# Final phase reworked: x reloaded straight into the working batches and normalised in place, gathers interleaved with base sums, and part of the ln_g multiply moved to GpSimd

A Trainium2 kernel in raw Bass, reviewed for correctness before it was run.

## The reference

~~~python
import numpy as np
import jax
import jax.numpy as jnp
def _softmax(x, axis=-1):
    return jax.nn.softmax(x, axis=axis)
def _gelu(x):
    return jax.nn.gelu(x, approximate=True)
def _silu(x):
    return jax.nn.silu(x)
def _sigmoid(x):
    return jax.nn.sigmoid(x)
def _layernorm(x, axis=-1, eps=1e-05):
    m = jnp.mean(x, axis=axis, keepdims=True)
    v = jnp.var(x, axis=axis, keepdims=True)
    return (x - m) / jnp.sqrt(v + eps)
def _scatter_add(tgt, idx, src, axis=0):
    return tgt.at[idx].add(src)
def _segment_sum(src, seg, n):
    return jax.ops.segment_sum(src, seg, n)
kernel_name = 'mk_prb_d1_jaxref_r8_9cd6d6'
def setup_inputs(seed: int=0):
    np.random.seed(seed)
    _w = jnp.asarray
    def _L0_attn_setup():
        import jax, jax.numpy as jnp
        import numpy as np
        D_MODEL = 128
        HIDDEN = 256
        D_STATE = 16
        KERN = 3
        BATCH = 2
        SEQ = 256
        def _layernorm(x, g, b, eps=1e-05):
            m = jnp.mean(x, axis=-1, keepdims=True)
            v = jnp.var(x, axis=-1, keepdims=True)
            return (x - m) * jax.lax.rsqrt(v + eps) * g + b
        key = jax.random.key(seed)
        ks = jax.random.split(key, 10)
        w_scale = 0.02
        return {'x': jax.random.normal(ks[0], (BATCH, SEQ, D_MODEL), jnp.float32), 'W_x': jax.random.normal(ks[1], (HIDDEN, D_MODEL), jnp.float32) * w_scale, 'b_x': jnp.zeros((HIDDEN,), jnp.float32), 'W_g': jax.random.normal(ks[2], (HIDDEN, D_MODEL), jnp.float32) * w_scale, 'b_g': jnp.zeros((HIDDEN,), jnp.float32), 'conv_w': jax.random.normal(ks[3], (HIDDEN, 1, KERN), jnp.float32) * 0.3, 'conv_b': jnp.zeros((HIDDEN,), jnp.float32), 'A_raw': jax.random.normal(ks[4], (HIDDEN, D_STATE), jnp.float32), 'B_ssm': jax.random.normal(ks[5], (HIDDEN, D_STATE), jnp.float32), 'C_ssm': jax.random.normal(ks[6], (HIDDEN, D_STATE), jnp.float32), 'W_dt': jax.random.normal(ks[7], (HIDDEN, D_MODEL), jnp.float32) * w_scale, 'b_dt': jnp.zeros((HIDDEN,), jnp.float32), 'W_out': jax.random.normal(ks[8], (D_MODEL, HIDDEN), jnp.float32) * w_scale, 'b_out': jnp.zeros((D_MODEL,), jnp.float32), 'ln_g': jnp.ones((D_MODEL,), jnp.float32), 'ln_b': jnp.zeros((D_MODEL,), jnp.float32)}
    _L0_attn_in = _L0_attn_setup()
    def _L0_ffn_setup():
        import jax, jax.numpy as jnp
        import numpy as np
        HIDDEN = 128
        NUM_EXPERTS = 8
        TOP_K = 2
        B, S = (2, 256)
        key = jax.random.key(seed)
        k1, k2, k3, k4, k5 = jax.random.split(key, 5)
        d, dff, E = (HIDDEN, 4 * HIDDEN, NUM_EXPERTS)
        x = jax.random.normal(k1, (B, S, d), dtype=jnp.float32)
        W1 = jax.random.normal(k2, (E, d, dff), dtype=jnp.float32) * (1.0 / np.sqrt(d))
        b1 = jax.random.normal(k3, (E, dff), dtype=jnp.float32) * 0.01
        W2 = jax.random.normal(k4, (E, dff, d), dtype=jnp.float32) * (1.0 / np.sqrt(dff))
        b2 = jax.random.normal(k5, (E, d), dtype=jnp.float32) * 0.01
        return {'x': x, 'W1': W1, 'b1': b1, 'W2': W2, 'b2': b2}
    _L0_ffn_in = _L0_ffn_setup()
    _d = {'L0_attn_x': _L0_attn_in['x'], 'L0_attn_W_x': _L0_attn_in['W_x'], 'L0_attn_b_x': _L0_attn_in['b_x'], 'L0_attn_W_g': _L0_attn_in['W_g'], 'L0_attn_b_g': _L0_attn_in['b_g'], 'L0_attn_conv_w': _L0_attn_in['conv_w'], 'L0_attn_conv_b': _L0_attn_in['conv_b'], 'L0_attn_A_raw': _L0_attn_in['A_raw'], 'L0_attn_B_ssm': _L0_attn_in['B_ssm'], 'L0_attn_C_ssm': _L0_attn_in['C_ssm'], 'L0_attn_W_dt': _L0_attn_in['W_dt'], 'L0_attn_b_dt': _L0_attn_in['b_dt'], 'L0_attn_W_out': _L0_attn_in['W_out'], 'L0_attn_b_out': _L0_attn_in['b_out'], 'L0_attn_ln_g': _L0_attn_in['ln_g'], 'L0_attn_ln_b': _L0_attn_in['ln_b'], 'L0_ffn_W1': _L0_ffn_in['W1'], 'L0_ffn_b1': _L0_ffn_in['b1'], 'L0_ffn_W2': _L0_ffn_in['W2'], 'L0_ffn_b2': _L0_ffn_in['b2']}
    _x0 = _d['L0_attn_x']
    _d['L0_attn_x'] = jax.random.normal(jax.random.fold_in(jax.random.key(seed), 1), (32, 256, 128), dtype=_x0.dtype)
    del _x0
    return _d
def reference(L0_attn_x, L0_attn_W_x, L0_attn_b_x, L0_attn_W_g, L0_attn_b_g, L0_attn_conv_w, L0_attn_conv_b, L0_attn_A_raw, L0_attn_B_ssm, L0_attn_C_ssm, L0_attn_W_dt, L0_attn_b_dt, L0_attn_W_out, L0_attn_b_out, L0_attn_ln_g, L0_attn_ln_b, L0_ffn_W1, L0_ffn_b1, L0_ffn_W2, L0_ffn_b2):
    def _L0_attn_ref(x, W_x, b_x, W_g, b_g, conv_w, conv_b, A_raw, B_ssm, C_ssm, W_dt, b_dt, W_out, b_out, ln_g, ln_b):
        import jax, jax.numpy as jnp
        import numpy as np
        D_MODEL = 128
        HIDDEN = 256
        D_STATE = 16
        KERN = 3
        BATCH = 2
        SEQ = 256
        def _layernorm(x, g, b, eps=1e-05):
            m = jnp.mean(x, axis=-1, keepdims=True)
            v = jnp.var(x, axis=-1, keepdims=True)
            return (x - m) * jax.lax.rsqrt(v + eps) * g + b
        u = jnp.einsum('bld,hd->blh', x, W_x) + b_x
        g = jax.nn.sigmoid(jnp.einsum('bld,hd->blh', x, W_g) + b_g)
        pad = conv_w.shape[-1] // 2
        h = jax.lax.conv_general_dilated(jnp.transpose(u, (0, 2, 1)), conv_w, window_strides=(1,), padding=[(pad, pad)], feature_group_count=conv_w.shape[0], dimension_numbers=('NCH', 'OIH', 'NCH')) + conv_b[None, :, None]
        h = jnp.transpose(h, (0, 2, 1))
        u = u * g + h * (1.0 - g)
        dt = jax.nn.softplus(jnp.einsum('bld,hd->blh', x, W_dt) + b_dt).mean(axis=(0, 1))
        dt = jnp.clip(dt, 0.001, 2.0)
        A = -jax.nn.softplus(A_raw)
        A_d = jnp.exp(A * dt[:, None])
        B_d = (A_d - 1.0) / (A + 1e-06) * B_ssm
        Bsz, L, H = u.shape
        S = A_d.shape[1]
        def step(carry, u_t):
            new = A_d[None] * carry + B_d[None] * u_t[:, :, None]
            y_t = jnp.einsum('bhs,hs->bh', new, C_ssm)
            return (new, y_t)
        init = jnp.zeros((Bsz, H, S), dtype=u.dtype)
        _, ys = jax.lax.scan(step, init, jnp.transpose(u, (1, 0, 2)))
        y = jnp.transpose(ys, (1, 0, 2))
        out = jnp.einsum('blh,dh->bld', y, W_out) + b_out
        return _layernorm(x + out, ln_g, ln_b)
    def _L0_ffn_ref(x, W1, b1, W2, b2):
        import jax, jax.numpy as jnp
        import numpy as np
        HIDDEN = 128
        NUM_EXPERTS = 8
        TOP_K = 2
        B, S = (2, 256)
        Bm, Sm, d = x.shape
        E = W1.shape[0]
        x_flat = x.reshape(-1, d)
        h = jnp.mod(x_flat[:, :TOP_K].sum(axis=1).astype(jnp.int32), E)
        sel = jnp.stack([h, jnp.mod(h + 1, E)], axis=1)
        def step(acc, params):
            e, W1e, b1e, W2e, b2e = params
            w = jnp.any(sel == e, axis=1).astype(x.dtype) / TOP_K
            y = jnp.maximum(x_flat @ W1e + b1e, 0.0) @ W2e + b2e
            return (acc + w[:, None] * y, None)
        init = jnp.zeros_like(x_flat)
        out_flat, _ = jax.lax.scan(step, init, (jnp.arange(E), W1, b1, W2, b2))
        return out_flat.reshape(Bm, Sm, d)
    x = L0_attn_x
    xn = _layernorm(x, axis=-1)
    x = x + _L0_attn_ref(xn, L0_attn_W_x, L0_attn_b_x, L0_attn_W_g, L0_attn_b_g, L0_attn_conv_w, L0_attn_conv_b, L0_attn_A_raw, L0_attn_B_ssm, L0_attn_C_ssm, L0_attn_W_dt, L0_attn_b_dt, L0_attn_W_out, L0_attn_b_out, L0_attn_ln_g, L0_attn_ln_b) + _L0_ffn_ref(xn, L0_ffn_W1, L0_ffn_b1, L0_ffn_W2, L0_ffn_b2)
    return x
_drawn_inputs = setup_inputs
def setup_inputs(seed=0):
    import zlib
    import numpy as np
    out = dict(_drawn_inputs(seed))
    spreads = {'L0_attn_b_x': (0.0, 0.1),
     'L0_attn_b_g': (0.0, 0.8),
     'L0_attn_conv_b': (0.0, 0.1),
     'L0_attn_b_dt': (0.0, 2.0),
     'L0_attn_b_out': (0.0, 0.1),
     'L0_attn_ln_g': (1.0, 0.2),
     'L0_attn_ln_b': (0.0, 0.1)}
    factors = {'L0_attn_W_g': 5.976, 'L0_attn_W_dt': 64.0, 'L0_ffn_b1': 23.194, 'L0_ffn_b2': 8.0}
    for name, (base, spread) in spreads.items():
        noise = np.random.default_rng([zlib.crc32(name.encode()), seed]).standard_normal(out[name].shape)
        drawn = base * np.exp(spread * noise) if base else spread * noise
        out[name] = jnp.asarray(drawn.astype(out[name].dtype))
    for name, factor in factors.items():
        out[name] = (out[name] * factor).astype(out[name].dtype)
    return out
~~~

## The kernel before

This version passed the check below.

Parts that the change does not touch are left out, as marked.

~~~python
from contextlib import ExitStack
import numpy as np
import concourse.bass as bass
from concourse import mybir
ALU = mybir.AluOpType
ACT = mybir.ActivationFunctionType
AX_X = mybir.AxisListType.X
F32 = mybir.dt.float32
F32R = mybir.dt.float32r
BF16 = mybir.dt.bfloat16
I32 = mybir.dt.int32
U32 = mybir.dt.uint32
P = 128
Q = 32
NQ = P // Q
FT = 256
EPS = 1e-5
SOFT = 20.0
DT_MIN, DT_MAX = 0.001, 2.0
def ssm_moe_layer(nc, x, W_x, b_x, W_g, b_g, conv_w, conv_b, A_raw, B_ssm, C_ssm, W_dt, b_dt,
                  W_out, b_out, ln_g, ln_b, W1, b1, W2, b2, out):
    B, L, D = x.shape
    H, S = A_raw.shape
    E, _, DFF = W1.shape
    assert D == P and H % P == 0 and DFF % P == 0 and L % P == 0
    NTOK = B * L
    NT = NTOK // P
    HB = H // P
    KB = DFF // P
    NC = L // Q
    BC = B * NC
    CH = 512
    NCH = NTOK // CH
    TPC = CH // P
    NG = P // NQ
    NPAIR = HB * NG // 2
    PPB = NG // 2
    MAXT = (NTOK + E * (FT - 1)) // FT
    ROWS = (MAXT + 2) * FT
    QT = 4
    TQ = NT // QT
    TA_ = 11
    GB = 4
    NGATE = B // GB
    FH = FT // P
    AV = 2
    NYP = 8
    with ExitStack() as ctx:
        def sb(name, shape, dt=F32):
            return ctx.enter_context(nc.sbuf_tensor(name, shape, dt))
        def sem(name):
            return ctx.enter_context(nc.semaphore(name))
        xs_dram = nc.dram_tensor("sorted_tokens", [ROWS, D], F32).ap()
        ys_dram = nc.dram_tensor("sorted_outputs", [ROWS, D], F32).ap()
        RA = sb("RA", [P, NTOK])
        RB = sb("RB", [P, HB, NTOK])
        RC = sb("RC", [P, HB, NTOK])
        XN = RA[:, :].rearrange("p (t d) -> p t d", d=D)
        UT = [RA[:, :].rearrange("p (g c) -> p g c", g=NG), RC[:, 0, :].rearrange("p (g c) -> p g c", g=NG)]
        YT = [RC[:, 1, :], RA[:, :]]
        INTRA = RB[:, 0, :].rearrange("p (g m) -> p g m", m=P)
        NGRP = HB * NG
        INJ = RB[:, 1, 0:NGRP * NQ * S].rearrange("p (g m) -> p g m", m=NQ * S)
        READ = RB[:, 1, NGRP * NQ * S:NGRP * NQ * S + NPAIR * P].rearrange("p (r m) -> p r m", m=P)
        RR = sb("RR", [P, 7 * CH], F32R)
        xh = [RR[:, s * CH:(s + 1) * CH] for s in range(2)]
        xl = [RR[:, (2 + s) * CH:(3 + s) * CH] for s in range(2)]
        PW = RR[:, 4 * CH:4 * CH + 2 * 3 * HB * P].rearrange("p (v j m) -> p v j m", v=2, m=P)
        W1h = [RR[:, s * DFF:(s + 1) * DFF] for s in range(3)]
        W1l = [RR[:, (3 + s) * DFF:(4 + s) * DFF] for s in range(3)]
        XT = RR[:, 6 * DFF:6 * DFF + 2 * FT]
        XTF = sb("XTF", [P, FT])
        AR = sb("AR", [P, 11 * CH])
        xin = [AR[:, s * CH:(s + 1) * CH].rearrange("p (t d) -> p t d", d=D) for s in range(2)]
        mb = [AR[:, (2 + s) * CH:(3 + s) * CH] for s in range(2)]
        eb = [AR[:, (4 + s) * CH:(5 + s) * CH] for s in range(2)]
        junk = AR[:, 6 * CH:7 * CH]
        W2S = [AR[:, s * DFF:(s + 1) * DFF].rearrange("p (k d) -> p k d", k=KB) for s in range(3)]
        W1RAW = [AR[:, 3 * CH:4 * CH], AR[:, 9 * CH:10 * CH], AR[:, 10 * CH:11 * CH]]
        def raw_slot(k):
            return k + 1 if k < 2 else 0 if k == 2 else k % 3
        def raw_loads(k):
            return sum(raw_slot(j) == raw_slot(k) for j in range(k + 1))
        HID = [AR[:, (4 + 2 * n) * CH:(6 + 2 * n) * CH].rearrange("p (k t) -> p k t", k=KB) for n in range(2)]
        XSIN = AR[:, 8 * CH:8 * CH + FT].rearrange("p (h d) -> p h d", h=FH)
        YSB = AR[:, 8 * CH + FT:9 * CH].rearrange("p (h d) -> p h d", h=FH)
        TG = AR[:, 9 * CH:11 * CH]
        identity = sb("identity", [P, P])
        vrows = sb("vrows", [8 + E * KB, P])
        VC = sb("VC", [P, 8 + E * KB])
# ... lines 91 to 97 left out
        b2p = sb("b2p", [P, D])
        lng = sb("lng", [P, D])
        lnb = sb("lnb", [P, D])
        bo = sb("bo", [P, D])
# ... lines 102 to 115 left out
        mean = sb("mean", [P, NT])
        rstd = sb("rstd", [P, NT])
        nmr = sb("nmr", [P, NT])
        posi = sb("posi", [P, NT], U32)
        tsi = sb("tsi", [P, E + 1], I32)
        cmask = sb("cmask", [P, B * NC], BF16)
        A32 = sb("A32", [P, NPAIR])
        AP2 = sb("AP2", [P, 2, NPAIR])
        half4 = sb("half4", [P, 2, NQ])
        half = sb("half", [P, 2])
        jv = sb("jv", [P, Q + 1])
        jr = sb("jr", [P, Q])
        FST = [sb(f"FST{k}", [P, 8, 6]) for k in range(2)]
        fs = [[sb(f"fs{n}_{k}", [P, 8]) for n in range(5)] for k in range(3)]
        o = [0]
        def carve(region, n, dt=F32):
            a = region[:, o[0]:o[0] + n]
            o[0] += n
            return a if dt == F32 else a.bitcast(dt)
        RC1 = RC[:, 1, :]
        ZERO = carve(RC1, 10 * D)
        ST = carve(RC1, NT * 6).rearrange("p (t k) -> p t k", k=6)
        lt = [carve(RC1, NT) for _ in range(12)]
        ti = carve(RC1, NT, I32)
        OH = carve(RC1, E * NT // 2, BF16)
        PI = carve(RC1, E * NT)
        PA = carve(RC1, E * NT)
        ONE = carve(RC1, E * NT)
        ULT = carve(RC1, P // 2, BF16)
        ONEB = carve(RC1, P // 2, BF16)
# ... lines 146 to 149 left out
        WRAW = carve(RC1, (3 * HB + HB) * D).rearrange("p (j d) -> p j d", d=D)
        NS2 = HB * S * (Q + 1)
        o[0] = 0
        EX = carve(RC1, NS2).rearrange("p (b s j) -> p b s j", b=HB, s=S)
        ER = carve(RC1, HB * S * Q).rearrange("p (b s j) -> p b s j", b=HB, s=S)
        KP = carve(RC1, HB * (2 * Q - 1)).rearrange("p (b j) -> p b j", b=HB)
        TA = carve(RC1, HB * (Q + 1) * Q)
        TB = carve(RC1, HB * (Q + 1) * Q)
        D0 = [AR[:, n * BC:(n + 1) * BC] for n in range(2)]
        SX = [AR[:, (2 + n) * BC:(3 + n) * BC] for n in range(2)]
        TB8 = 8
        NB8 = NT // TB8
        TC = TB8 * D
        def batch(region, k):
            return region[:, k * TC:(k + 1) * TC].rearrange("p (t d) -> p t d", d=D)
        NAR = NB8 // 2
        GA = [batch(AR[:, 2 * CH:], n) for n in range(NAR)] + [batch(RB[:, 0, 0:NTOK // 2], n) for n in range(NB8 - NAR)]
        INJ0, INJ1 = RB[:, 1, 0:NTOK // 4], RB[:, 1, NTOK // 4:NTOK // 2]
        READ0, READ1 = RB[:, 1, NTOK // 2:3 * NTOK // 4], RB[:, 1, 3 * NTOK // 4:NTOK]
        VV = [batch(INJ0, 0), batch(INJ0, 1), batch(INJ1, 0), batch(INJ1, 1), batch(AR, 0)]
        VV += [batch(RC[:, 0, :], n) for n in range(3)]
        XR = [batch(READ0, 0), batch(READ0, 1)] + [batch(RB[:, 0, NTOK // 2:], n) for n in range(4)]
        XR += [batch(READ1, 0), batch(READ1, 1)]
        assert NB8 == 8 and NG * P == NTOK // 2 and NG * NQ * S == NTOK // 4 and PPB * P == NTOK // 4
        PS = ctx.enter_context(nc.psum_tensor("PS", [P, 8, 512], F32))
        ps = [PS[:, n, :] for n in range(8)]
        s_x = [sem(f"x_loaded_{q}") for q in range(QT)]
        s_small = sem("small_loaded")
        s_wraw = sem("weights_loaded")
        s_const = sem("pool_constants")
        s_dve = sem("vector_chain")
        s_act = sem("scalar_chain")
        s_lnv = sem("variance_ready")
        s_lny = sem("rstd_estimate_ready")
        s_nmr = sem("scales_ready")
        s_nrm = sem("xn_quarter_ready_vector")
        s_nra = sem("xn_quarter_ready_scalar")
        s_wsh = sem("w1_high_ready")
        s_step = sem("pool_steps")
        s_step2 = sem("vector_steps")
        s_fg = sem("last_scaled")
        s_fp = sem("last_part_normalised_vector")
        s_actl = sem("last_log_ready")
        s_wt = sem("weights_transposed")
# ... lines 194 to 219 left out
        s_jv = sem("iotas_ready")
        s_mat = sem("matrices_ready")
        s_w1 = [sem(f"w1_loaded_{s}") for s in range(3)]
        s_w2 = [sem(f"w2_loaded_{s}") for s in range(3)]
        s_ws = sem("w1_split")
        s_b2 = sem("b2_pair_ready")
        s_xs = sem("sorted_tile_loaded")
        s_tt = sem("sorted_tile_transposed")
        s_xtr = sem("sorted_tile_in_place")
        s_xlo = sem("sorted_tile_low_ready")
        s_m1 = [sem(f"expert_{n}_hidden") for n in "ab"]
        s_re = [sem(f"expert_{n}_relu") for n in "ab"]
        s_m2 = sem("expert_output_summed")
        s_m2a = sem("first_expert_read")
        s_ysb = sem("expert_output_in_sbuf")
# ... lines 235 to 237 left out
        s_d0 = sem("decay_row_ready")
        s_scan = sem("states_ready")
        s_yps = sem("pair_output_ready")
        s_yev = sem("pair_output_in_sbuf")
# ... lines 242 to 259 left out
        ZR = 10
        XSR = ROWS // P
        NZ = -(-XSR // ZR)
        YR = (ROWS - NTOK) // P
# ... lines 264 to 274 left out
        NSMALL = len(small)
        def gate_cols(n):
            return slice(n * GB * L, (n + 1) * GB * L)
        def expert_bounds(eng):
            eng.wait_ge(s_pos, 1)
            return [0] + [eng.value_load(tsi[0:1, e:e + 1], min_val=e, max_val=MAXT) for e in range(1, E + 1)]
        block = ctx.enter_context(nc.Block())
        @block.sync
        def _(sp):
            sp.sem_inc(s_yst, 16)
            for q in range(QT):
                sp.dma_start(XN[:, q * TQ:(q + 1) * TQ, :], x_v[:, q * TQ:(q + 1) * TQ, :]).then_inc(s_x[q], 16)
            for dst, src in small:
                sp.dma_start(dst, src, allow_slow_non_contiguous=True).then_inc(s_small, 16)
            sp.wait_ge(s_zero, 1)
            for n in range(NZ):
                w = min(ZR, XSR - n * ZR) * D
                sp.dma_start(xs_z[:, n * ZR * D:n * ZR * D + w], ZERO[:, 0:w]).then_inc(s_fill, 16)
            sp.dma_start(ys_dram[NTOK:ROWS, :].rearrange("(p r) d -> p (r d)", p=P)[:, 0:ZR * D], ZERO).then_inc(s_fill, 16)
            sp.dma_start(ys_dram[NTOK:ROWS, :].rearrange("(p r) d -> p (r d)", p=P)[:, ZR * D:], ZERO[:, 0:YR * D - ZR * D]
                         ).then_inc(s_fill, 16)
            for k in range(2):
# ... lines 297 to 309 left out
            def load_w2(k):
                sp.dma_start(W2S[k % 3], W2[k % E].rearrange("(k p) d -> p k d", p=P)).then_inc(s_w2[k % 3], 16)
                sp.dma_start(b2s[:, k % 3, :], b2[k % E:k % E + 1, :].broadcast_to([P, D])).then_inc(s_w2[k % 3], 16)
            bounds = expert_bounds(sp)
            sp.wait_ge(s_scat, 16 * NT)
            sp.dma_start(XSIN, xs_v[0]).then_inc(s_xs, 16)
            for s in range(2):
                sp.wait_ge(s_xt[s], NCH // 2)
# ... lines 318 to 323 left out
            sp.wait_ge(s_tt, 1)
            sp.dma_start(XSIN, xs_v[1]).then_inc(s_xs, 16)
            w1_before = {1: [3], 2: [4, 5], 3: [6], 4: [7], 5: [8]}
            for g in range(E):
                if 1 <= g < E - 1:
                    sp.wait_ge(s_m2, bounds[g])
                    load_w2(g + 2)
                for k in w1_before.get(g, []):
                    if k == 4:
                        sp.wait_ge(s_earg, 1)
                    if k == 3 or k >= 6:
                        sp.wait_ge(s_ws, k if k == 3 else k - 2)
                    load_w1(k)
                with sp.Fori(bounds[g], bounds[g + 1]) as i:
                    sp.wait_ge(s_tt, i + 2)
                    sp.dma_start(XSIN, xs_v[bass.ds(i + 2, 1)].rearrange("o p h d -> p (o h) d")).then_inc(s_xs, 16)
                    sp.wait_ge(s_yad, i + 1)
                    sp.dma_start(ys_v[bass.ds(i, 1)].rearrange("o p h d -> p (o h) d"), YSB).then_inc(s_yst, 16)
            for n in range(NB8):
                if n == 0:
                    sp.wait_ge(s_yps, PPB)
                if n == 2:
                    sp.wait_ge(s_yps, NPAIR)
                sp.dma_start(XR[n], x_v[:, n * TB8:(n + 1) * TB8, :]).then_inc(s_xr[n], 16)
            for n in range(NB8):
                sp.wait_ge(s_fo, n + 1)
                sp.dma_start(out_v[:, n * TB8:(n + 1) * TB8, :], VV[n]).then_inc(s_out, 16)
            sp.wait_ge(s_out, 16 * NB8)
        @block.gpsimd
        def _(pool):
            nc.gpsimd.memset(ZERO, 0.0).then_inc(s_zero, 1)
            nc.gpsimd.iota(jv[:, :], [[1, Q + 1]], base=0, channel_multiplier=0,
                           allow_small_or_imprecise_dtypes=True).then_inc(s_jv, 1)
            nc.gpsimd.iota(jr[:, :], [[-1, Q]], base=Q - 1, channel_multiplier=0,
                           allow_small_or_imprecise_dtypes=True).then_inc(s_jv, 1)
            nc.gpsimd.memset(identity[:, :], 0.0).then_inc(s_const, 1)
            nc.gpsimd.memset(ULT, 1.0).then_inc(s_const, 1)
            nc.gpsimd.memset(cmask[:, :], 1.0).then_inc(s_const, 1)
            pool.wait_ge(s_const, 3)
            nc.gpsimd.affine_select(out=identity[:, :], in_=identity[:, :], compare_op=ALU.not_equal, fill=1.0, base=0,
                                    pattern=[[-1, P]], channel_multiplier=1).then_inc(s_const, 1)
            nc.gpsimd.affine_select(out=ULT, in_=ULT, compare_op=ALU.is_gt, fill=0.0, base=0,
                                    pattern=[[1, P]], channel_multiplier=-1).then_inc(s_const, 1)
            nc.gpsimd.affine_select(out=cmask[:, :].rearrange("p (b c) -> p b c", c=NC),
                                    in_=cmask[:, :].rearrange("p (b c) -> p b c", c=NC), compare_op=ALU.is_gt,
                                    fill=0.0, base=0, pattern=[[0, B], [1, NC]], channel_multiplier=0).then_inc(s_const, 1)
            for q in range(QT):
                pool.wait_ge(s_nmr, q + 1)
                for t in range(q * TQ, (q + 1) * TQ - TA_):
                    ins = nc.gpsimd.tensor_scalar(XN[:, t, :], XN[:, t, :], mean[:, t:t + 1], rstd[:, t:t + 1],
                                                  ALU.subtract, ALU.mult)
                ins.then_inc(s_nrm, 1)
            pool.wait_ge(s_nrm, QT)
            pool.wait_ge(s_nra, QT)
            pool.wait_ge(s_pos, 1)
            pool.wait_ge(s_fill, 16 * (NZ + 2))
            for t in range(NT):
                nc.gpsimd.indirect_dma_start(out=xs_dram, out_offset=bass.IndirectOffsetOnAxis(ap=posi[:, t:t + 1], axis=0),
                                             in_=XN[:, t, :], in_offset=None).then_inc(s_scat, 16)
            def low_part(i):
                pool.wait_ge(s_xtr, i + 1)
                nc.gpsimd.tensor_tensor(XT[:, FT:2 * FT], XTF[:, :], XT[:, 0:FT].bitcast(F32), ALU.subtract
                                        ).then_inc(s_xlo, 1)
            bounds = expert_bounds(pool)
            low_part(0)
            for g in range(E):
                pool.wait_ge(s_w2[g % 3], 32 * (g // 3 + 1))
                pool.wait_ge(s_w2[(g + 1) % 3], 32 * ((g + 1) // 3 + 1))
                if g >= 1:
                    pool.wait_ge(s_yad, bounds[g])
                nc.gpsimd.tensor_tensor(b2p[:, :], b2s[:, g % 3, :], b2s[:, (g + 1) % 3, :], ALU.add).then_inc(s_b2, 1)
                pool.wait_ge(s_b2, 3 * g + 1)
                nc.gpsimd.tensor_scalar(b2p[:, :], b2p[:, :], 0.5, 0.0, ALU.mult, ALU.add).then_inc(s_b2, 1)
                pool.wait_ge(s_b2, 3 * g + 2)
                pool.wait_ge(s_small, 16 * NSMALL)
                nc.gpsimd.tensor_tensor(b2p[:, :], b2p[:, :], lnb[:, :], ALU.add).then_inc(s_b2, 1)
                pool.wait_ge(s_b2, 3 * g + 3)
                with pool.Fori(bounds[g], bounds[g + 1]) as i:
                    low_part(i + 1)
                    pool.wait_ge(s_ysb, i + 2)
                    nc.gpsimd.tensor_tensor(YSB, YSB, b2p[:, :].rearrange("p (o d) -> p o d", o=1).broadcast_to([P, FH, D]),
                                            ALU.add).then_inc(s_yad, 1)
            pool.wait_ge(s_yst, bounds[E] * 16 + 16)
            for n in range(NB8):
                if n == 0:
                    pool.wait_ge(s_m2, bounds[E])
                    pool.wait_ge(s_xs, bounds[E] * 16 + 32)
                    pool.sem_inc(s_step, 1)
                    pool.wait_ge(s_mat, 1)
                if n == NAR:
                    pool.wait_ge(s_yps, PPB)
                for t in range(TB8):
                    nc.gpsimd.indirect_dma_start(out=GA[n][:, t, :], out_offset=None, in_=ys_dram,
                                                 in_offset=bass.IndirectOffsetOnAxis(
                                                     ap=posi[:, n * TB8 + t:n * TB8 + t + 1], axis=0)).then_inc(s_gat[n], 16)
            for n in range(NB8):
                pool.wait_ge(s_gat[n], 16 * TB8)
                pool.wait_ge(s_xr[n], 16)
                nc.gpsimd.tensor_tensor(GA[n], GA[n], XR[n], ALU.add).then_inc(s_base, 1)
            pool.wait_ge(s_base, NB8)
            for n in range(NB8 - 1):
                pool.wait_ge(s_fg, n + 1)
                nc.gpsimd.tensor_tensor(VV[n], VV[n], GA[n], ALU.add).then_inc(s_fo, 1)
        @block.scalar
        def _(act):
            act.sem_inc(s_ysb, 1)
            nc.scalar.preload_act_table_set("natural_log_exp_and_others")
            act.dma_start(WRAW[:, 0:HB, :], W_dt.rearrange("(b p) d -> p b d", p=P)).then_inc(s_wraw, 16)
            act.dma_start(WRAW[:, HB:2 * HB, :], W_x.rearrange("(b p) d -> p b d", p=P)).then_inc(s_wraw, 16)
            act.dma_start(WRAW[:, 2 * HB:3 * HB, :], W_g.rearrange("(b p) d -> p b d", p=P)).then_inc(s_wraw, 16)
            act.dma_start(WRAW[:, 3 * HB:4 * HB, :].rearrange("p b d -> p (b d)"), W_out).then_inc(s_wraw, 16)
            def quarter(q):
                act.wait_ge(s_lnv, q + 1)
                c = slice(q * TQ, (q + 1) * TQ)
                nc.scalar.activation(lt[5][:, c], lt[4][:, c], ACT.Ln).then_inc(s_act, 1)
                act.wait_ge(s_act, q + 1)
                nc.scalar.activation(lt[6][:, c], lt[5][:, c], ACT.Exp, scale=-0.5).then_inc(s_lny, 1)
            def normalise(q):
                act.wait_ge(s_nmr, q + 1)
                for t in range((q + 1) * TQ - TA_, (q + 1) * TQ):
                    ins = nc.scalar.activation(XN[:, t, :], XN[:, t, :], ACT.Identity, scale=rstd[:, t:t + 1],
                                               bias=nmr[:, t:t + 1])
                ins.then_inc(s_nra, 1)
# ... lines 447 to 459 left out
            def gate_input(c, odd):
                if odd:
                    act.wait_ge(s_pr[1][HB - 1], c + 1)
                    nc.scalar.activation(RB[:, HB - 1, bass.ds(c * CH, CH)], ps[4 + HB - 1], ACT.Identity,
                                         bias=bx[:, HB - 1:HB]).then_inc(s_ue[HB - 1], 1)
                for hb in range(HB):
                    act.wait_ge(s_pr[2][hb], c + 1)
                    nc.scalar.activation(RC[:, hb, bass.ds(c * CH, CH)], ps[6 + hb], ACT.Identity,
                                         bias=bg[:, hb:hb + 1]).then_inc(s_ge[hb], 1)
            def softplus(c):
# ... lines 470 to 477 left out
            act.wait_ge(s_vc, 1)
            bounds = expert_bounds(act)
            act.wait_ge(s_fill, 16 * (NZ + 2))
            softplus(0)
# ... lines 482 to 495 left out
            NPIECE = HB * NGATE
            RCF = RC[:, :, :].rearrange("p b t -> p (b t)")
            def gate_piece(n):
                z = RCF[:, bass.ds(n * (GB * L), GB * L)]
                nc.scalar.activation(z, z, ACT.Sigmoid, scale=-1.0).then_inc(s_sig, 1)
            def place_tile(i):
                act.wait_ge(s_tt, i + 1)
# ... lines 503 to 518 left out
            for g in range(E):
                if g == 2:
                    with act.If(bounds[2] < NPIECE):
                        with act.Fori(bounds[2], NPIECE) as n:
                            gate_piece(n)
                    nc.scalar.preload_act_table_set("natural_log_exp_and_others")
                    act.wait_ge(s_earg, 1)
                    nc.scalar.activation(EX, EX, ACT.Exp)
                    nc.scalar.activation(ER, ER, ACT.Exp).then_inc(s_eexp, 1)
                with act.Fori(bounds[g], bounds[g + 1]) as i:
                    for n in range(2):
                        e = (g + n) % E
                        for k in range(KB):
                            if k % 2 == 0:
                                act.wait_ge(s_m1[n], i * KB + (k + 2))
                            nc.scalar.activation(HID[n][:, k, :], ps[2 * n + k // 2][:, (k % 2) * FT:(k % 2 + 1) * FT],
                                                 ACT.Relu, bias=B1C[:, e, k:k + 1]).then_inc(s_re[n], 1)
                    place_tile(i + 1)
                    if g < 2:
                        with act.If(i < NPIECE):
                            gate_piece(nc.s_assert_within(i, 0, NPIECE - 1, skip_runtime_bounds_check_because="the If"))
                    act.wait_ge(s_m2, i + 1)
                    act.wait_ge(s_yst, i * 16 + 16)
                    for h in range(FH):
                        ins = nc.scalar.activation(YSB[:, h, :], ps[5 + h][:, 0:D], ACT.Copy, scale=0.5)
                    ins.then_inc(s_ysb, 1)
            def again(n):
                act.wait_ge(s_xr[n], 16)
                if n == 4:
                    act.wait_ge(s_scan, NPAIR)
                if n == 5:
                    act.wait_ge(s_ytr, 2 * NYP)
                for t in range(TB8):
                    ti_ = n * TB8 + t
                    ins = nc.scalar.activation(VV[n][:, t, :], XR[n][:, t, :], ACT.Identity, scale=rstd[:, ti_:ti_ + 1],
                                               bias=nmr[:, ti_:ti_ + 1])
                ins.then_inc(s_xa, 1)
            AHEAD = 3
            for r in range(NPAIR):
                hb, rp = divmod(r, PPB)
                act.wait_ge(s_yps, r + 1)
                nc.scalar.activation(UT[hb][:, 2 * rp:2 * rp + 2, :],
                                     PS[:, 2 + 2 * (r % 3):4 + 2 * (r % 3), 0:BC], ACT.Copy).then_inc(s_yev, 1)
                if r in (NPAIR - 8, NPAIR - 5):
                    again((r - NPAIR + 8) // 3)
            again(2)
            def apply(n):
                f = fs[n % 3]
                act.wait_ge(s_fr, n + 1)
                for t in range(TB8 - AV):
                    ins = nc.scalar.activation(VV[n][:, t, :], VV[n][:, t, :], ACT.Identity,
                                               scale=f[3][:, t:t + 1], bias=f[4][:, t:t + 1])
                ins.then_inc(s_fn, 1)
            for n in range(NB8):
                f = fs[n % 3]
                act.wait_ge(s_fv, n + 1)
                nc.scalar.activation(f[2][:, :], f[1][:, :], ACT.Ln).then_inc(s_actl, 1)
                act.wait_ge(s_actl, n + 1)
                nc.scalar.activation(f[3][:, :], f[2][:, :], ACT.Exp, scale=-0.5).then_inc(s_fy, 1)
                if n >= 1:
                    apply(n - 1)
                if n + AHEAD - 1 < NB8 and n >= 1:
                    again(n + AHEAD - 1)
            apply(NB8 - 1)
        @block.vector
        def _(dve):
# ... lines 585 to 589 left out
            V = nc.vector
# ... lines 591 to 618 left out
            def scales(q):
                c = slice(q * TQ, (q + 1) * TQ)
                dve.wait_ge(s_lny, q + 1)
                link(V.tensor_copy(rstd[:, c], lt[6][:, c]))
                refine(lt[4][:, c], rstd[:, c], lt[7][:, c], lt[8][:, c])
                link(V.tensor_tensor(xd, XN[:, c, 0:2], mean[:, c].rearrange("p (t o) -> p t o", o=1).broadcast_to([P, TQ, 2]),
                                     ALU.subtract))
                V.scalar_tensor_tensor(nmr[:, c], mean[:, c], -1.0, rstd[:, c], ALU.mult, ALU.mult).then_inc(s_nmr, 1)
                link(V.tensor_tensor(xd, xd, rstd[:, c].rearrange("p (t o) -> p t o", o=1).broadcast_to([P, TQ, 2]),
                                     ALU.mult))
                link(V.tensor_tensor(lt[0][:, c], xd[:, :, 0], xd[:, :, 1], ALU.add))
# ... lines 630 to 737 left out
            def split_weights(k):
                dve.wait_ge(s_w1[raw_slot(k)], 16 * raw_loads(k))
                if k >= 3:
                    dve.wait_ge(s_m2, bounds[k - 2])
                dve.sem_inc(s_step2, 1)
                V.tensor_copy(W1h[k % 3], W1RAW[raw_slot(k)]).then_inc(s_wsh, 1)
# ... lines 744 to 799 left out
            KT = TA[:, 0:HB * Q * S].rearrange("p (b j s) -> p b j s", b=HB, s=S)
# ... lines 801 to 807 left out
            TO = TA[:, 0:HB * Q * Q].rearrange("p (b i j) -> p b i j", b=HB, j=Q)
            TT = TB[:, 0:HB * Q * Q].rearrange("p (b g i) -> p b g i", b=HB, i=Q)
# ... lines 810 to 812 left out
            link(V.transpose(TB[:, 0:HB * Q * Q].rearrange("p (b g i) -> p b i g", b=HB, i=Q), TO))
            IN5 = RB[:, 0, :].rearrange("p (b g q i) -> p b g q i", b=HB, q=NQ, i=Q)
            for q in range(NQ):
                r = slice(Q * q, Q * q + Q)
# ... lines 817 to 819 left out
            IE = TA[:, 0:HB * S * Q].rearrange("p (b s j) -> p b s j", b=HB, s=S)
            IT = TB[:, 0:HB * S * Q].rearrange("p (b g s) -> p b g s", b=HB, s=S)
            for hb in range(HB):
                ins = V.tensor_tensor(IE[:, hb], ER[:, hb],
                                      sv[:, hb, :].rearrange("p (s o) -> p s o", o=1).broadcast_to([P, S, Q]), ALU.mult)
            link(ins)
            link(V.transpose(TB[:, 0:HB * S * Q].rearrange("p (b g s) -> p b s g", b=HB, s=S), IE))
# ... lines 827 to 832 left out
            RD = TA.rearrange("p (b i x) -> p b i x", b=HB, x=Q)
            for hb in range(HB):
                for rep in range(Q // S):
                    V.tensor_tensor(RD[:, hb, 0:Q, rep * S:(rep + 1) * S],
                                    EX[:, hb, :, 1:Q + 1].rearrange("p s j -> p j s"),
                                    Cssm[:, hb, :].rearrange("p (o s) -> p o s", o=1).broadcast_to([P, Q, S]), ALU.mult)
                    ins = V.tensor_copy(RD[:, hb, Q, rep * S:(rep + 1) * S], EX[:, hb, :, Q])
            link(ins)
# ... lines 841 to 844 left out
            RT = TB.rearrange("p (r a i) -> p a r i", a=2, i=Q + 1)
# ... lines 846 to 853 left out
            link(V.tensor_tensor(A32[:, :], AP2[:, 0, :], AP2[:, 1, :], ALU.add))
            dve.wait_ge(s_re[0], bounds[E] * KB)
            for n in range(2):
                ins = V.memset(ps[n][:, 0:BC].rearrange("p (b c) -> p b c", c=NC)[:, :, 0], 0.0)
            ins.then_inc(s_mat, 1)
            def y_piece(hb, n):
                if n == 0:
                    dve.wait_ge(s_yev, (hb + 1) * PPB)
                w = BC // NYP
                V.transpose(YT[hb][:, n * w * Q:(n + 1) * w * Q].rearrange("p (c i) -> p c i", i=Q),
                            UT[hb][:, :, n * w:(n + 1) * w].rearrange("p g c -> p c g")).then_inc(s_ytr, 1)
            dve.wait_ge(s_m2, bounds[E])
            for r in range(NPAIR):
                if r >= 2:
                    dve.wait_ge(s_yps, r - 1)
                V.tensor_scalar(D0[r % 2], cmask[:, :], A32[:, r:r + 1], None, ALU.mult).then_inc(s_d0, 1)
                dve.wait_ge(s_d0, r + 1)
                dve.wait_ge(s_inj, r + 1)
                V.tensor_tensor_scan(SX[r % 2], D0[r % 2], ps[r % 2][:, 0:BC], 0.0, ALU.mult, ALU.add).then_inc(s_scan, 1)
                if 1 <= r - PPB <= NYP:
                    y_piece(0, r - PPB - 1)
            for n in range(2):
                y_piece(1, n)
            lng_b = lng[:, :].rearrange("p (o d) -> p o d", o=1).broadcast_to([P, TB8, D])
            def sums(n):
                dve.wait_ge(s_xa, n + 1)
                vv, st, f = VV[n], FST[n % 2], fs[n % 3]
                for j in range(2):
                    dve.wait_ge(s_po, 2 * n + j + 1)
                    half = vv[:, j * 4:(j + 1) * 4, :]
                    ins = V.tensor_tensor(half, ps[4 + (2 * n + j) % 4].rearrange("p (t d) -> p t d", d=D), half, ALU.add)
                    ins.then_inc(s_v, 1)
                dve.wait_ge(s_v, 2 * n + 2)
                for t in range(TB8):
                    ins = V.bn_stats(st[:, t, :], vv[:, t, :])
                link(ins)
                if n >= 3:
                    dve.wait_ge(s_fn, n - 2)
                variance(st[:, :, :], f[0][:, :], f[1][:, :], f[2][:, :], f[4][:, :])
                V.tensor_scalar(f[1][:, :], f[2][:, :], EPS, None, ALU.add).then_inc(s_fv, 1)
            def finish(n):
                vv = VV[n]
                dve.wait_ge(s_fn, n + 1)
                dve.wait_ge(s_fp, n + 1)
                V.tensor_tensor(vv, vv, lng_b, ALU.mult).then_inc(s_fg, 1)
                if n == NB8 - 1:
                    dve.wait_ge(s_fg, n + 1)
                    dve.wait_ge(s_base, NB8)
                    dve.wait_ge(s_fo, NB8 - 1)
                    V.tensor_tensor(vv, vv, GA[n], ALU.add).then_inc(s_fo, 1)
            sums(0)
            for n in range(NB8):
                f = fs[n % 3]
                dve.wait_ge(s_fy, n + 1)
                refine(f[1][:, :], f[3][:, :], f[2][:, :], f[4][:, :])
                V.scalar_tensor_tensor(f[4][:, :], f[0][:, :], -1.0, f[3][:, :], ALU.mult, ALU.mult).then_inc(s_fr, 1)
                dve.wait_ge(s_fr, n + 1)
                vv = VV[n]
                for t in range(TB8 - AV, TB8):
                    ins = V.tensor_scalar(vv[:, t, :], vv[:, t, :], f[3][:, t:t + 1], f[4][:, t:t + 1], ALU.mult, ALU.add)
                ins.then_inc(s_fp, 1)
                for k in range(2 * n + 2, min(2 * n + 4, NYP)):
                    y_piece(1, k)
                if n + 1 < NB8:
                    sums(n + 1)
                if n >= 1:
                    finish(n - 1)
            finish(NB8 - 1)
        @block.tensor
        def _(pe):
            T = nc.tensor
# ... lines 925 to 929 left out
            R = 8 + E * KB
# ... lines 931 to 971 left out
            def transpose_tile(i):
                pe.wait_ge(s_xs, i * 16 + 16)
                for h in range(FH):
                    ins = T.transpose(ps[4][:, h * P:(h + 1) * P], XSIN[:, h, :], identity[:, :])
# ... lines 976 to 982 left out
            for g in range(E):
# ... lines 984 to 986 left out
                with pe.Fori(bounds[g], bounds[g + 1]) as i:
# ... lines 988 to 998 left out
                    for n in range(2):
                        slot = (g + n) % 3
                        for k in range(KB):
                            pe.wait_ge(s_re[n], i * KB + (k + 1))
                            for h in range(FH):
                                ins = T.matmul(ps[5 + h][:, 0:D], HID[n][:, k, h * P:(h + 1) * P], W2S[slot][:, k, :],
                                               start=(n == 0 and k == 0), stop=(n == 1 and k == KB - 1))
                    ins.then_inc(s_m2, 1)
            pe.wait_ge(s_mat, 1)
            def inject(r):
                hb, rp = divmod(r, PPB)
                if r >= 2:
                    pe.wait_ge(s_scan, r - 1)
                for ab in range(2):
                    g = 2 * rp + ab
# ... lines 1014 to 1018 left out
            for r in range(NPAIR):
# ... lines 1020 to 1024 left out
                if r == 1:
                    pe.wait_ge(s_xtr, bounds[E] + 1)
                    pe.wait_ge(s_ysb, bounds[E] + 1)
                banks = [ps[2 + 2 * (r % 3) + ab][:, 0:BC] for ab in range(2)]
                for ab in range(2):
                    g = 2 * rp + ab
                    T.matmul(banks[ab], INTRA[:, hb * NG + g, :], UT[hb][:, g, :], start=True, stop=False)
                pe.wait_ge(s_scan, r + 1)
                for ab in range(2):
                    rows = slice(64 * ab, 64 * ab + 64)
                    ins = T.matmul(banks[ab], READ[rows, r, :], SX[r % 2][rows, :], start=False, stop=True)
                ins.then_inc(s_yps, 1)
            pe.wait_ge(s_yev, NPAIR)
            for n in range(NT // 4):
                pe.wait_ge(s_ytr, NYP + n * NYP // (NT // 4) + 1)
                if n >= 4:
                    pe.wait_ge(s_v, n - 3)
# ... lines 1042 to 1048 left out
_INS = ['x', 'W_x', 'b_x', 'W_g', 'b_g', 'conv_w', 'conv_b', 'A_raw', 'B_ssm', 'C_ssm', 'W_dt', 'b_dt', 'W_out', 'b_out',
        'ln_g', 'ln_b']
_INS = ['L0_attn_' + n for n in _INS] + ['L0_ffn_' + n for n in ('W1', 'b1', 'W2', 'b2')]
_OUTS = [((32, 256, 128), 'float32')]
def kernel(**inputs):
# ... lines 1054 to 1059 left out
    for name in _INS:
        a = _np.ascontiguousarray(inputs[name])
        arrays[f"in_{name}_dram"] = a
        args.append(nc.dram_tensor(f"in_{name}_dram", a.shape, _mybir.dt.from_np(a.dtype), kind="ExternalInput").ap())
    for i, (shape, dtype) in enumerate(_OUTS):
        dt = _mybir.dt.from_np(_np.dtype(dtype))
        args.append(nc.dram_tensor(f"out_{i}_dram", shape, dt, kind="ExternalOutput").ap())
# ... lines 1067 to 1071 left out
~~~

## The change

The last phase used separate buffers for the reloaded x (`XR`) and for the working batches (`VV`). Now x is loaded into `VV` itself, over the INJ and READ halves that each head block has finished with. GpSimd adds it into the gathered expert output, and ScalarE then normalises it in place. The gathers are interleaved with these base sums so that the first batches are ready early, and ScalarE runs one batch further ahead. GpSimd also takes the `ln_g` multiply of the first `NPM = 5` batches, which relieves the VectorE tail.

~~~diff
--- before.py
+++ after.py
@@ -42,8 +42,9 @@
     TA_ = 11
     GB = 4
     NGATE = B // GB
     FH = FT // P
+    NPM = 5
     AV = 2
     NYP = 8
     with ExitStack() as ctx:
         def sb(name, shape, dt=F32):
@@ -163,17 +164,14 @@
         def batch(region, k):
             return region[:, k * TC:(k + 1) * TC].rearrange("p (t d) -> p t d", d=D)
         NAR = NB8 // 2
         GA = [batch(AR[:, 2 * CH:], n) for n in range(NAR)] + [batch(RB[:, 0, 0:NTOK // 2], n) for n in range(NB8 - NAR)]
-        INJ0, INJ1 = RB[:, 1, 0:NTOK // 4], RB[:, 1, NTOK // 4:NTOK // 2]
-        READ0, READ1 = RB[:, 1, NTOK // 2:3 * NTOK // 4], RB[:, 1, 3 * NTOK // 4:NTOK]
-        VV = [batch(INJ0, 0), batch(INJ0, 1), batch(INJ1, 0), batch(INJ1, 1), batch(AR, 0)]
-        VV += [batch(RC[:, 0, :], n) for n in range(3)]
-        XR = [batch(READ0, 0), batch(READ0, 1)] + [batch(RB[:, 0, NTOK // 2:], n) for n in range(4)]
-        XR += [batch(READ1, 0), batch(READ1, 1)]
+        TH = NTOK // 4
+        VV = [batch(RB[:, 1, o4:], k) for o4 in (0, 2 * TH, TH, 3 * TH) for k in range(2)]
         assert NB8 == 8 and NG * P == NTOK // 2 and NG * NQ * S == NTOK // 4 and PPB * P == NTOK // 4
         PS = ctx.enter_context(nc.psum_tensor("PS", [P, 8, 512], F32))
         ps = [PS[:, n, :] for n in range(8)]
+        lng_b = lng[:, :].rearrange("p (o d) -> p o d", o=1).broadcast_to([P, TB8, D])
         s_x = [sem(f"x_loaded_{q}") for q in range(QT)]
         s_small = sem("small_loaded")
         s_wraw = sem("weights_loaded")
         s_const = sem("pool_constants")
@@ -339,13 +337,11 @@
                     sp.dma_start(XSIN, xs_v[bass.ds(i + 2, 1)].rearrange("o p h d -> p (o h) d")).then_inc(s_xs, 16)
                     sp.wait_ge(s_yad, i + 1)
                     sp.dma_start(ys_v[bass.ds(i, 1)].rearrange("o p h d -> p (o h) d"), YSB).then_inc(s_yst, 16)
             for n in range(NB8):
-                if n == 0:
-                    sp.wait_ge(s_yps, PPB)
-                if n == 2:
-                    sp.wait_ge(s_yps, NPAIR)
-                sp.dma_start(XR[n], x_v[:, n * TB8:(n + 1) * TB8, :]).then_inc(s_xr[n], 16)
+                if n % (NB8 // 2) == 0:
+                    sp.wait_ge(s_yps, PPB if n == 0 else NPAIR)
+                sp.dma_start(VV[n], x_v[:, n * TB8:(n + 1) * TB8, :]).then_inc(s_xr[n], 16)
             for n in range(NB8):
                 sp.wait_ge(s_fo, n + 1)
                 sp.dma_start(out_v[:, n * TB8:(n + 1) * TB8, :], VV[n]).then_inc(s_out, 16)
             sp.wait_ge(s_out, 16 * NB8)
@@ -403,26 +399,40 @@
                     pool.wait_ge(s_ysb, i + 2)
                     nc.gpsimd.tensor_tensor(YSB, YSB, b2p[:, :].rearrange("p (o d) -> p o d", o=1).broadcast_to([P, FH, D]),
                                             ALU.add).then_inc(s_yad, 1)
             pool.wait_ge(s_yst, bounds[E] * 16 + 16)
-            for n in range(NB8):
-                if n == 0:
-                    pool.wait_ge(s_m2, bounds[E])
-                    pool.wait_ge(s_xs, bounds[E] * 16 + 32)
-                    pool.sem_inc(s_step, 1)
-                    pool.wait_ge(s_mat, 1)
-                if n == NAR:
-                    pool.wait_ge(s_yps, PPB)
+            def gather(n):
                 for t in range(TB8):
                     nc.gpsimd.indirect_dma_start(out=GA[n][:, t, :], out_offset=None, in_=ys_dram,
                                                  in_offset=bass.IndirectOffsetOnAxis(
                                                      ap=posi[:, n * TB8 + t:n * TB8 + t + 1], axis=0)).then_inc(s_gat[n], 16)
-            for n in range(NB8):
+            def base(n):
                 pool.wait_ge(s_gat[n], 16 * TB8)
                 pool.wait_ge(s_xr[n], 16)
-                nc.gpsimd.tensor_tensor(GA[n], GA[n], XR[n], ALU.add).then_inc(s_base, 1)
+                nc.gpsimd.tensor_tensor(GA[n], GA[n], VV[n], ALU.add).then_inc(s_base, 1)
+            pool.wait_ge(s_m2, bounds[E])
+            pool.wait_ge(s_xs, bounds[E] * 16 + 32)
+            pool.sem_inc(s_step, 1)
+            pool.wait_ge(s_mat, 1)
+            for n in range(NAR):
+                gather(n)
+            pool.wait_ge(s_yps, PPB)
+            gather(4)
+            base(0)
+            base(1)
+            gather(5)
+            base(2)
+            base(3)
+            gather(6)
+            gather(7)
+            for n in range(4, NB8):
+                base(n)
             pool.wait_ge(s_base, NB8)
             for n in range(NB8 - 1):
+                if n < NPM:
+                    pool.wait_ge(s_fn, n + 1)
+                    pool.wait_ge(s_fp, n + 1)
+                    nc.gpsimd.tensor_tensor(VV[n], VV[n], lng_b, ALU.mult).then_inc(s_fg, 1)
                 pool.wait_ge(s_fg, n + 1)
                 nc.gpsimd.tensor_tensor(VV[n], VV[n], GA[n], ALU.add).then_inc(s_fo, 1)
         @block.scalar
         def _(act):
@@ -542,27 +552,24 @@
                     for h in range(FH):
                         ins = nc.scalar.activation(YSB[:, h, :], ps[5 + h][:, 0:D], ACT.Copy, scale=0.5)
                     ins.then_inc(s_ysb, 1)
             def again(n):
-                act.wait_ge(s_xr[n], 16)
-                if n == 4:
-                    act.wait_ge(s_scan, NPAIR)
-                if n == 5:
-                    act.wait_ge(s_ytr, 2 * NYP)
+                act.wait_ge(s_base, n + 1)
                 for t in range(TB8):
                     ti_ = n * TB8 + t
-                    ins = nc.scalar.activation(VV[n][:, t, :], XR[n][:, t, :], ACT.Identity, scale=rstd[:, ti_:ti_ + 1],
+                    ins = nc.scalar.activation(VV[n][:, t, :], VV[n][:, t, :], ACT.Identity, scale=rstd[:, ti_:ti_ + 1],
                                                bias=nmr[:, ti_:ti_ + 1])
                 ins.then_inc(s_xa, 1)
-            AHEAD = 3
+            AHEAD = 4
             for r in range(NPAIR):
                 hb, rp = divmod(r, PPB)
                 act.wait_ge(s_yps, r + 1)
                 nc.scalar.activation(UT[hb][:, 2 * rp:2 * rp + 2, :],
                                      PS[:, 2 + 2 * (r % 3):4 + 2 * (r % 3), 0:BC], ACT.Copy).then_inc(s_yev, 1)
-                if r in (NPAIR - 8, NPAIR - 5):
-                    again((r - NPAIR + 8) // 3)
+                if r in (NPAIR - 9, NPAIR - 6):
+                    again((r - NPAIR + 9) // 3)
             again(2)
+            again(3)
             def apply(n):
                 f = fs[n % 3]
                 act.wait_ge(s_fr, n + 1)
                 for t in range(TB8 - AV):
@@ -873,9 +880,8 @@
                 if 1 <= r - PPB <= NYP:
                     y_piece(0, r - PPB - 1)
             for n in range(2):
                 y_piece(1, n)
-            lng_b = lng[:, :].rearrange("p (o d) -> p o d", o=1).broadcast_to([P, TB8, D])
             def sums(n):
                 dve.wait_ge(s_xa, n + 1)
                 vv, st, f = VV[n], FST[n % 2], fs[n % 3]
                 for j in range(2):
@@ -892,9 +898,12 @@
                 variance(st[:, :, :], f[0][:, :], f[1][:, :], f[2][:, :], f[4][:, :])
                 V.tensor_scalar(f[1][:, :], f[2][:, :], EPS, None, ALU.add).then_inc(s_fv, 1)
             def finish(n):
                 vv = VV[n]
+                if n < NPM:
+                    return
                 dve.wait_ge(s_fn, n + 1)
+                dve.wait_ge(s_fg, n)
                 dve.wait_ge(s_fp, n + 1)
                 V.tensor_tensor(vv, vv, lng_b, ALU.mult).then_inc(s_fg, 1)
                 if n == NB8 - 1:
                     dve.wait_ge(s_fg, n + 1)
~~~

## The check

The check is the build for the chip, then a run in the instruction-level simulator with its race detector on. The run must end, and the outputs must be finite and agree with the reference within bounds. The ways it can end:

A. it passes
B. a data race: two accesses to the same memory (SBUF, PSUM or DRAM) that nothing orders, a PSUM bank conflict among them
C. a semaphore race: a wait that different increments can meet, or an increment or clear that is not ordered with a wait and can change what the wait sees
D. deadlock or hang: instructions wait on each other for ever, whether the build finds the cycle, the simulator stops, or the run times out
E. NaN or inf turns up in an output or on the way
F. wrong values: finite, but they differ from the reference by more than the check allows
G. a read of memory that was never written or still holds another tile's data, or an access out of bounds
H. the build refuses the kernel: no space, an operand or instruction that the hardware rules do not allow, or a check of the builder such as low-precision accumulation
I. the chip stops the program with an error

## The review, before the run

Sizes: NTOK 8192, NT 64, NPAIR 32, PPB 16, NB8 8, batch 1024 columns, TH 2048.

**Overlay of VV on INJ/READ.** This is the riskiest part.
- INJ takes `RB[:, 1]` columns 0–4095 (64 groups of 64). READ takes 4096–8191 (32 pairs of 128).
- The offsets `(0, 2 * TH, TH, 3 * TH)` put VV[0..1] at 0–2047 and VV[2..3] at 4096–6143. These are INJ and READ of head block 0.
- VV[4..5] at 2048–4095 and VV[6..7] at 6144–8191 are the halves of head block 1.
- SP waits `s_yps >= PPB` before batch 0 and `NPAIR` before batch 4. PE works in order, so `s_yps` 16 follows inject(15) and the READ matmul of pair 15. An inject(16) running ahead reads only block 1's half.
- This assumes INJ is indexed with the head block outermost, as `INTRA[:, hb * NG + g, :]` is. The inject line itself is not shown.

**In-place reuse of VV[n].**
- The chain is SP load → `s_xr[n]` → pool `base(n)` reads → `s_base` → act `again(n)` → `s_xa` → DVE `sums(n)`.
- `base` runs in order 0..7 and only pool increments `s_base`. So `act.wait_ge(s_base, n + 1)` means exactly that base(n) has read the raw x.
- The dropped act waits on `s_scan` and `s_ytr` protected `AR` and `RC[:, 0]`, which VV no longer uses.

**GA.** GA[0..3] lie in AR 1024–5119, clear of D0/SX at 0–1023, behind the unchanged `s_m2`/`s_xs`/`s_mat` waits. GA[4..7] overlay INTRA of block 0, and all their gathers follow `pool.wait_ge(s_yps, PPB)`.

**Deadlock.**
- Act stops at r = 23 for base(0) and at r = 26 for base(1). Both need only `s_yps` 16, the loads behind it and gathers 0 and 1. Act has by then evacuated pairs 0–23, so PE is past pair 15.
- base(4) needs `s_yps` 32. That needs act past again(1), which base(1) has already released.
- again(2) and again(3) come after the pair loop. `AHEAD = 4` yields again(4..7) at n = 1..4, so each batch occurs once and in order.
- Pool's multiply of batch 4 needs act's apply(4) and DVE trip 4. DVE first waits for it in finish(5), in trip 6.

**s_fg, now incremented by two engines.**
- Pool makes increments 1–5 and DVE 6–8. `dve.wait_ge(s_fg, n)` with n = 5 holds DVE's first increment until pool's five are done.
- Pool's waits for 1–5 can be met only by pool's increments, and its waits for 6 and 7 only by DVE's. `s_fo` is handed over in the same way at 7, as before.

**Pool's ln_g multiply.**
- It waits for `s_fn` (ScalarE tiles 0–5) and `s_fp` (VectorE tiles 6–7). The following add waits for the multiply through `s_fg`.
- Pool has waited for `s_small` in its expert loop. The list is not shown, but that wait covers `lnb`, and `lng` should be in the same list.
- `lng_b` is now defined before either engine body uses it. Its broadcast operand is of the kind pool already uses with `b2p`.

**DVE without finish for n < 5.**
- The old finish waited for `s_fp` and `s_fn`, so the reuse of `fs[n % 3]` needs checking.
- `sums(m)` still waits `s_fn >= m - 2` for ScalarE's reads of f[3] and f[4].
- DVE's own reads are three batches back, with many linked DVE instructions between. DVE does not touch VV[n] again for n < 5.

**Output.** Each store waits `s_fo >= n + 1`, after the last write to VV[n]. Nothing reuses the batch.

**Numerics and shapes.** The arithmetic is the same fp32 arithmetic. The base sum takes raw x before normalisation overwrites it. All operands are in SBUF, so GpSimd may use them.

**Least trusted place:** releasing block 0's INJ half at `s_yps` 16. The old code first overwrote that half after `s_yps` 25. The layout closes the question if INJ is grouped as INTRA is.

Chances: A 90%, B 4%, C 2%, D 1.5%, E 0.3%, F 1%, G 0.5%, H 0.5%, I 0.2%.

Forecast: A.

## The result

The version passed the check.

## Why

The version passed, and the printed lines account for most of the ordering that the new overlay needs.

**x loaded over INJ and READ.** The offsets `(0, 2 * TH, TH, 3 * TH)`, with TH = 2048, put VV[0..3] on the halves of INJ and READ that belong to head block 0, and VV[4..7] on those of block 1. SP loads the first four after `s_yps` 16 and the rest after `s_yps` 32.

Increment 16 of `s_yps` proves that pairs 0–15 are done with their matrices. The READ matmul of pair r follows `pe.wait_ge(s_scan, r + 1)`, and the scan of pair r follows `dve.wait_ge(s_inj, r + 1)`. So, if inject(r) makes increment r + 1 of `s_inj` (the incrementing line is left out), the injection, the scan and the read of pair 15 all lie before that increment.

Offsets in plain ascending order would have put VV[2..3] on INJ of block 1. The load would then have come while later pairs of head block 1 still needed it (not run).

**One buffer for raw and normalised x.** `base(n)` waits for `s_xr[n]`, reads VV[n] and increments `s_base`. In the printed lines only pool increments that semaphore, in batch order. ScalarE overwrites VV[n] only after `act.wait_ge(s_base, n + 1)`. Had `again` kept its wait on `s_xr[n]`, ScalarE could have overwritten x under the base sum (not run).

**Order of bases on pool.** In code order ScalarE calls `again(1)` at r = 26, having evacuated pairs 0–26. Pool runs `base(1)` before `gather(5)`, and `base(4)` only after all gathers. `base(1)` needs no count of `s_yps` above 16.

Suppose `base(4)` stood ahead of `base(1)`. It needs `s_xr[4]`, hence `s_yps` 32. With three bank pairs in rotation, `2 + 2 * (r % 3)`, PE could get no further than pair 29 while ScalarE stood at r = 26. Pool would wait for PE, PE for ScalarE and ScalarE for pool (not run; PE's wait for a free bank is among the lines left out).

**Two engines on s_fg.** Pool makes increments 1–5 and VectorE 6–8. `dve.wait_ge(s_fg, n)` with n = 5 holds VectorE's first increment until pool's fifth. Without it, VectorE's increment could have met one of pool's waits (not run).

This wait closes no cycle. VectorE meets it in `finish(5)`, trip 6. Pool's multiply of batch 4 needs VectorE's trip 4 and `apply(4)`. ScalarE reaches `apply(4)` in its trip 5, after `s_fv` 6, which comes from `sums(5)` in VectorE's trip 4.

**AHEAD = 4.** `again` runs for 0 and 1 inside the pair loop, for 2 and 3 after it, and for 4–7 in trips 1–4. Each batch gets one call, in the order that `s_xa` counts. With the old value of 3, batch 3 would have had a second call in trip 1, and batch 7 its call one trip later (not run).

**ln_g on GpSimd.** The multiply waits for both parts of the normalisation, `s_fn` and `s_fp`. The add that follows waits for the multiply through `s_fg`.

**Not settled.** The matmul in `inject` that reads INJ, and the list that loads `lng`, are left out above. The pass fits INJ grouped with the head block outermost and `lng` covered by the earlier `s_small` wait, but the printed lines do not prove either. No time is shown, so whether the change saves any is open.

## On a chip

The pass says nothing of speed on a chip. The Trainium skill's "SBUF — State Buffer" page says that a VectorE instruction with two SBUF inputs and a GpSimd instruction that reads SBUF contend for a shared port, the later one waiting until the earlier has finished, so moving five multiplies to GpSimd may gain less than it seems. No chip run is shown.

## The review in hindsight

The forecast was right. What decided it was placing every VV batch by column number on INJ and READ and matching each half to the `s_yps` count that releases it, together with the observation that `s_base` has one incrementing engine.

The split of `s_fg` into increments 1–5 and 6–8, with `dve.wait_ge(s_fg, n)` as the hand-over, closed the most likely semaphore race. The deadlock paragraph rightly found that `base(1)` frees ScalarE before `base(4)` needs `s_yps` 32.

One step was thinner than it had to be: "PE works in order, so `s_yps` 16 follows inject(15)". PE's order alone does not show it, since the place of the `inject` calls in the pair loop is left out. The waits of the chain `s_inj` → scan → `s_scan` → READ matmul → `s_yps` are printed and show the same wherever those calls stand, provided that `inject` makes one increment of `s_inj` per pair, a line that is also left out. The review marked the grouping of INJ and the loading of `lng` as unseen, which was fair.

## What to carry to other kernels

When a buffer is laid over operands that are still in use, write out the column range of each piece and the semaphore count that proves its last reader done, and check that pieces are filled in the order in which they fall free. When a step becomes in-place, the overwriting engine must wait for the last reader of the old contents, not only for the load. When a second engine begins to increment a semaphore, list which counts each engine makes and find the wait that separates the two ranges.
